# A change to a kernel

A Trainium2 kernel in raw Bass. Each change is traced through the code before it is run; then its result is given, and at the end why.

## The inputs

From the reference program:

~~~python
kernel_name = 'mk_lm_tower_d1_tok_ids512_r4_3669be'
~~~

The reference program's inputs, by name, type and shape:

~~~text
x: int32 [8, 512]
L0_tok_emb_weight: float32 [125, 128]
L0_tok_conv_weight: float32 [128, 1, 2]
L0_attn_init_states: float32 [4, 64]
L0_attn_A: float32 [64, 64]
L0_attn_B: float32 [128, 256]
L0_attn_C: float32 [256, 128]
L0_attn_D: float32 [128, 128]
L0_ffn_ln_g: float32 [128]
L0_ffn_ln_b: float32 [128]
L0_ffn_attn_w: float32 [128, 128]
L0_ffn_attn_b: float32 [128]
L0_ffn_gate_w: float32 [8, 128]
L0_ffn_fc1_w: float32 [8, 512, 128]
L0_ffn_fc1_b: float32 [8, 512]
L0_ffn_fc2_w: float32 [8, 128, 512]
L0_ffn_fc2_b: float32 [8, 128]
L0_ffn_next_w: float32 [128, 128]
L0_ffn_next_b: float32 [128]
~~~

## The kernel

This version passes the check below. Parts that the changes do not touch are left out, as marked.

~~~python
from contextlib import ExitStack
import concourse.bass as bass
import numpy as np
from concourse import mybir
ALU = mybir.AluOpType
ACT = mybir.ActivationFunctionType
AX = mybir.AxisListType
F32 = mybir.dt.float32
BF16 = mybir.dt.bfloat16
F32R = mybir.dt.float32r
I32 = mybir.dt.int32
P = 128
NB = 8
L = 512
T = 16
NCH = L // T
NG = 2
GB = NB // NG
VOC = 125
NH, DH = 4, 64
NP = NH * DH // P
CH = 128
NE, HID = 8, 512
HC = HID // P
TQ = P // NCH
NQ = T // TQ
EXT = T + 1
HALF = L // 2
QMAX = 127.0
EPS = 1e-5
ROUND = 12582912.0
E2 = float(np.exp(np.float32(2.0)))
NS = 2
LEVELS = NCH.bit_length() - 1
HID_SLOTS = 4
CORR_SLOTS = 4
DVE_ROUND = NB - 2
HT_SLOTS = 4
LAG = 4
PA_COLS = dict(a=P, at=P, b=NP * P, init=NP, ln_g=1, ln_b=1, attn_b=1, next_b=1,
               fc1_b=NE * HC, fc2_b=NE)
PC_COLS = dict(ident=P, iota=1, tile=NQ)
PB_COLS = dict(nw=CH, c=NP * CH, d=CH, attn=CH)
def spans(cols):
    out, at = {}, 0
    for name, n in cols.items():
        out[name] = slice(at, at + n)
        at += n
    return out, at
PA, PA_N = spans(PA_COLS)
PB, PB_N = spans(PB_COLS)
PC, PC_N = spans(PC_COLS)
def build(nc, ids, rows, emb, conv, pack_a, pack_b, pack_c, sel, fc1, fc2, out):
    with ExitStack() as ctx:
        def sb(name, shape, dt=F32):
            return ctx.enter_context(nc.sbuf_tensor(name, shape, dt))
        def sem(name):
            return ctx.enter_context(nc.semaphore(name))
        pa = sb("pa", [P, PA_N])
        pc = sb("pc", [P, PC_N])
# ... lines 61 to 64 left out
        with ExitStack() as embedding:
            def sb_embedding(name, shape, dt=F32):
                return embedding.enter_context(nc.sbuf_tensor(name, shape, dt))
            emb_w = sb_embedding("emb_w", [VOC, CH])
            conv_w = sb_embedding("conv_w", [P, 2 * CH])
            q_e = sb_embedding("q_e", [VOC, CH])
            q_c = sb_embedding("q_c", [P, 2 * CH])
            prod = sb_embedding("prod", [VOC, 2, CH])
            tab = sb_embedding("tab", [VOC, 2, 2, CH], BF16)
# ... lines 74 to 78 left out
        ones1 = sb("ones1", [1, P])
        neg_half = sb("neg_half", [P, 2 * NQ])
        inv_e = sb("inv_e", [P, 1])
        inv_c = sb("inv_c", [P, 1])
        warm = sb("warm", [1, 1])
        amax_e = sb("amax_e", [VOC, 1])
        amax_row = sb("amax_row", [1, 1])
        scale_e = sb("scale_e", [P, 1])
        scale_c = sb("scale_c", [P, 1])
        scale_h = sb("scale_h", [P, 1])
# ... lines 89 to 92 left out
        uT = sb("uT", [P, NB, T, NCH])
        with ExitStack() as scan_only:
            def sb_scan(name, shape):
                return scan_only.enter_context(nc.sbuf_tensor(name, shape, F32))
# ... lines 97 to 107 left out
        X = sb("X", [P, NG, NP * GB, T, NCH])
        corr = sb("corr", [P, CORR_SLOTS, NP * GB, NCH])
        E = sb("E", [P, NG, NP * GB, NCH])
# ... lines 111 to 118 left out
        with ExitStack() as early:
            def sb_early(name, shape, dt=F32):
                return early.enter_context(nc.sbuf_tensor(name, shape, dt))
            fc2_w = sb_early("fc2_w", [P, NE * HID])
            fc1_w = sb_early("fc1_w", [P, NE * HID])
            ids_i = sb_early("ids_i", [2 * NB, EXT * NCH // 2], I32)
            ids_b = sb_early("ids_b", [2 * NB, EXT * NCH // 2], BF16)
            rowsel = sb_early("rowsel", [2 * NB, 2 * NB, P], BF16)
            centre = sb_early("centre", [P, P])
            attn_g = sb_early("attn_g", [P, CH])
            sel_f = sb_early("sel_f", [NS * NQ * NH, NP * P])
# ... lines 130 to 135 left out
        bank = [ctx.enter_context(nc.psum_tensor(f"bank{n}", [P, 512], F32)) for n in range(8)]
        bank_rt = bank[4][0:NS * NQ * NH, 0:P]
        ident = pc[:, PC["ident"]]
        ld_ids, ld_emb, ld_pa, ld_pb = sem("ld_ids"), sem("ld_emb"), sem("ld_pa"), sem("ld_pb")
        ld_pc, ld_sel, ld_fc1, ld_fc2 = sem("ld_pc"), sem("ld_sel"), sem("ld_fc1"), sem("ld_fc2")
        sel_ready, v2_ready, ld_conv = sem("sel_ready"), sem("v2_ready"), sem("ld_conv")
        pool_const = sem("pool_const")
        pool_link, dve_link = sem("pool_link"), sem("dve_link")
        ids_ready, amax_e_ready, amax_row_ready, tab_ready = (
            sem("ids_ready"), sem("amax_e_ready"), sem("amax_row_ready"), sem("tab_ready"))
        attn_g_ready, scale_c_ready, q_c_ready = sem("attn_g_ready"), sem("scale_c_ready"), sem("q_c_ready")
        amax_t_done, amax_bc_done = sem("amax_t_done"), sem("amax_bc_done")
        idb_done, oh_ready, gat_done, h_ready = sem("idb_done"), sem("oh_ready"), sem("gat_done"), sem("h_ready")
        st1_ready, mv1_ready, rstd1_ready, u_ready = (
            sem("st1_ready"), sem("mv1_ready"), sem("rstd1_ready"), sem("u_ready"))
        u_act_ready = sem("u_act_ready")
        u_t_done, uT_ready = sem("u_t_done"), sem("uT_ready")
# ... lines 153 to 173 left out
        def powers(n0, n1):
            return pw[:, n0:n1 + 1, :].rearrange("p n m -> p (n m)")
# ... lines 176 to 191 left out
        N_POW = len(prep)
        N_PREP = N_POW + 1
        PARTS = ((0, 0), (1, 0), (0, 1))
        def step_of(n):
            return pw[:, T, :] if n == 0 else pk[:, n, :]
        def ks_src(g, lv):
            return E[:, g, :, 0:NCH - 2 ** lv]
        def ks_dst(g, lv):
            return E[:, g, :, 2 ** lv:NCH]
        def ks_bank(g, lv):
            n = NP * GB * (NCH - 2 ** lv)
            return bank[(2, 6)[g]][:, 0:n].rearrange("p (a k) -> p a k", a=NP * GB)
        def x_step(g, i):
            return X[:, g, :, i, :]
        def expert(b, half):
            return (2 * b + half) % NE
        G0_STEPS = (0, 0, 0, 0, 0, 1, 2, 3, 4, 6)
        U_DVE = (2, 2, 2, 2, 2, 4, 4, 4)
        PREP_ROUND = ((1, 0), (1, 0), (1, 0), (1, 1), (1, 1), (1, 2), (1, 1), (1, 1), (1, 1), (1, 0))
        FUSE_STEPS = (6, 7, 8, 9, 12, 13, 14, 15)
        FUSED_FRONT = len(FUSE_STEPS) * NP // HC
        WITH_SECOND = 8
        PLAN = (
# ... lines 215 to 219 left out
        def embed_round_steps(b):
            return range(sum(G0_STEPS[:b]), sum(G0_STEPS[:b + 1]))
        assert sum(map(sum, PREP_ROUND)) == N_POW
        def prep_tasks(b, after):
            first = sum(map(sum, PREP_ROUND[:b])) + (PREP_ROUND[b][0] if after else 0)
            return range(first, first + PREP_ROUND[b][after])
        def numbered(plan):
            done, out = dict(step=LEVELS + WITH_SECOND, doubling=0, fuse=FUSED_FRONT, second=0), []
            for names in plan:
                place = []
                for name in names:
                    place.append((name, done[name]))
                    done[name] += 1
                out.append(place)
            assert done == dict(step=T, doubling=LEVELS, fuse=NE, second=T)
            return out
        plan = numbered(PLAN)
        def scan_work(j, n):
            return plan[8 * (j + 3) + n]
        P2_BANKS = ((4, 5, 0, 1), (6, 7))
        def fuse_bank(e):
            return bank[(0 if e < FUSED_FRONT else 4) + e % 2]
        def second_bank(g, i):
            return bank[P2_BANKS[g][i % len(P2_BANKS[g])]][:, 0:NP * GB * NCH]
        def out_bank(b, half):
            if b == NB - 1:
                return bank[half]
            return bank[0 if b == NB - 3 else 7]
        def wait_low(engine, part):
            k = part - 8 * DVE_ROUND
            if k < 0:
                engine.wait_ge(hid_lo_ready, part + 1)
            elif k % 2 == 0:
                engine.wait_ge(hid_lo_ready, 8 * DVE_ROUND + k // 2 + 1)
            else:
                engine.wait_ge(hid_lo_dve, k // 2 + 1)
        with nc.Block() as block:
            @block.sync
            def _(sp):
                sp.dma_start(emb_w[:], emb).then_inc(ld_emb, 16)
                sp.dma_start(ids_i[:], ids).then_inc(ld_ids, 16)
                sp.dma_start(rowsel[:].rearrange("r j p -> r (j p)"), rows).then_inc(ld_ids, 16)
                sp.dma_start(pa[:], pack_a).then_inc(ld_pa, 16)
                sp.dma_start(pw[:, 1, :], pack_a[:, PA["a"]]).then_inc(ld_pa, 16)
                sp.dma_start(pb[:], pack_b).then_inc(ld_pb, 16)
                sp.dma_start(fc2_w[:].rearrange("p (e m) -> p e m", e=NE), fc2).then_inc(ld_fc2, 16)
                sp.dma_start(sel_f[:], sel).then_inc(ld_sel, 16)
                sp.dma_start(fc1_w[:], fc1).then_inc(ld_fc1, 16)
                for b in range(NB - 1):
                    sp.wait_ge(res_ready, b + 1)
                    sp.dma_start(out[b], res[:, b % 2, :]).then_inc(stored[b % 2], 16)
                for half in range(2):
                    b, s = NB - 1, slice(half * HALF, (half + 1) * HALF)
                    sp.wait_ge(res_ready, NB + half)
                    sp.dma_start(out[b][:, s], res[:, b % 2, s]).then_inc(stored[b % 2], 16)
                sp.wait_ge(stored[0], 16 * (NB // 2))
                sp.wait_ge(stored[1], 16 * (NB // 2 + 1))
            @block.gpsimd
            def _(pool):
                nc.gpsimd.memset(ones1[:], 1.0).then_inc(pool_const, 1)
                nc.gpsimd.memset(neg_half[:], -0.5).then_inc(pool_const, 1)
                link = [0]
                def chained(ins):
                    link[0] += 1
                    ins.then_inc(pool_link, 1)
                    pool.wait_ge(pool_link, link[0])
                pool.wait_ge(pool_const, 2)
                pool.wait_ge(ld_pa, 32)
                for g in range(NG):
                    for a in range(NP):
                        nc.gpsimd.tensor_copy(E[:, g, a * GB:(a + 1) * GB, 0],
                                              pa[:, PA["init"]][:, a:a + 1].broadcast_to([P, GB])).then_inc(init_ready, 1)
                for b in range(NB):
                    pool.wait_ge(mv1_ready, b + 1)
                    r = rstd1[:, b, :]
                    chained(nc.gpsimd.tensor_scalar(tmp1[:, 0, :], mv1[:, b, :, 1], EPS, None, ALU.add))
                    chained(nc.gpsimd.tensor_tensor(r, tmp1[:, 0, :], neg_half[:, 0:NQ], ALU.pow))
                    chained(nc.gpsimd.tensor_tensor(tmp1[:, 1, :], mv1[:, b, :, 0], r, ALU.mult))
                    nc.gpsimd.tensor_scalar(shift1[:, b, :], tmp1[:, 1, :], -1.0, None, ALU.mult).then_inc(rstd1_ready, 1)
                pool.wait_ge(ld_sel, 16)
                nc.gpsimd.tensor_copy(sel_r[:], sel_f[:]).then_inc(sel_ready, 1)
                for e in range(NE):
                    if e == 0:
                        pool.wait_ge(ld_fc1, 16)
                    s = slice(e * HID, (e + 1) * HID)
                    chained(nc.gpsimd.tensor_copy(fc1_p[0][:, s], fc1_w[:, s]))
                    nc.gpsimd.tensor_tensor(fc1_p[1][:, s], fc1_w[:, s], fc1_p[0][:, s].bitcast(F32),
                                            ALU.subtract).then_inc(fc1_split, 1)
                for j in range(-3, NB):
                    for n in range(8):
                        if 0 <= j < DVE_ROUND or (j >= DVE_ROUND and n % 2 == 0):
                            m, (half, c) = 8 * j + n, divmod(n, HC)
                            pool.wait_ge(hid_ready, m + 1)
                            if j >= 1:
                                pool.wait_ge(o_done, 2 * (j - 1) + half + 1)
                            nc.gpsimd.tensor_tensor(hid_p[1][:, half, c, :], hid_f[:, m % HID_SLOTS, :],
                                                    hid_p[0][:, half, c, :].bitcast(F32),
                                                    ALU.subtract).then_inc(hid_lo_ready, 1)
                        if j < 0:
                            for what, i in scan_work(j, n):
                                if what == "doubling":
                                    pool.wait_ge(ks_copied, i + 1)
                                    nc.gpsimd.tensor_tensor(ks_dst(1, i), ks_dst(1, i), corr[:, i % 2, :, 2 ** i:NCH],
                                                            ALU.add).then_inc(ks_ready[1], 1)
                                if what == "second":
                                    pool.wait_ge(corr_ready, i + 1)
                                    nc.gpsimd.tensor_tensor(x_step(1, i), x_step(1, i), corr[:, i % CORR_SLOTS],
                                                            ALU.add).then_inc(x2_ready[1], 1)
                        b = j + 2
                        if n == 3 and 0 <= b < NB:
                            pool.wait_ge(v2_ready, b + 1)
                            nc.gpsimd.tensor_tensor(rstd2[:, b, :, :].rearrange("p s q -> p (s q)"),
                                                    spread2[:, b % 2, :, :].rearrange("p s q -> p (s q)"), neg_half[:],
                                                    ALU.pow).then_inc(rstd2_ready, 1)
            @block.scalar
            def _(act):
                act.dma_start(conv_w[:], conv[0:1, :].broadcast_to([P, 2 * CH])).then_inc(ld_conv, 16)
                act.dma_start(pc[:], pack_c).then_inc(ld_pc, 16)
                act.wait_ge(pool_const, 1)
                nc.scalar.activation(warm[:], ones1[0:1, 0:1], ACT.Gelu)
                def copy_out_prep(t):
                    act.wait_ge(prep_done, t + 1)
                    src = bank[4 + t % 2]
                    if t < N_POW:
                        dst = prep[t][0]
                        nc.scalar.activation(dst, src[:, 0:dst.shape[1]], ACT.Copy).then_inc(prep_ready, 1)
                    else:
                        nc.scalar.activation(attn_m[:], src[:, P:P + CH], ACT.Copy)
                        nc.scalar.activation(attn_c[:], src[:, 0:1], ACT.Identity, bias=pa[:, PA["attn_b"]])
                        nc.scalar.activation(out_c[:], src[:, 1:1 + NE], ACT.Identity,
                                             bias=pa[:, PA["next_b"]]).then_inc(prep_ready, 1)
                def copy_fused(e):
                    act.wait_ge(fused_done, e + 1)
                    nc.scalar.activation(out_p[0][:, e, :], fuse_bank(e)[:], ACT.Copy).then_inc(fused_ready, 1)
                def copy_step(g, i):
                    for a in range(NP):
                        act.wait_ge(step_done[g], NP * i + a + 1)
                        src = bank[6 + a][:, 0:GB * NCH].rearrange("p (b k) -> p b k", k=NCH)
                        s = slice(a * GB, (a + 1) * GB)
                        nc.scalar.activation(X[:, g, s, i, :], src, ACT.Copy).then_inc(x_ready[g], 1)
                        if i == T - 1:
                            nc.scalar.activation(E[:, g, s, 1:NCH], src[:, :, 0:NCH - 1],
                                                 ACT.Copy).then_inc(ends_ready[g], 1)
                act.wait_ge(ld_pa, 32)
                for b in range(NB + 2):
                    if b < NB:
                        act.wait_ge(gat_done, b + 1)
                        if b == 0:
                            act.wait_ge(tab_ready, 1)
                        nc.scalar.activation(h[:, b, :], bank[2][:], ACT.Relu, scale=scale_h[:]).then_inc(h_ready, 1)
                    for t in prep_tasks(b, 0):
                        copy_out_prep(t)
                    if b >= 2:
                        act.wait_ge(u_t_done, b - 1)
                        nc.scalar.activation(uT[:, b - 2, :, :].rearrange("p i k -> p (i k)"), bank[3][:],
                                             ACT.Copy).then_inc(uT_ready, 1)
                    for t in prep_tasks(b, 1):
                        copy_out_prep(t)
                    if 1 <= b <= NB and U_DVE[b - 1] < NQ:
                        act.wait_ge(rstd1_ready, b)
                        if b == 1:
                            act.wait_ge(h_ready, 1)
                        if b >= 3:
                            act.wait_ge(u_t_done, b - 2)
# ... lines 384 to 477 left out
            def _(dve):
                link = [0]
                def chained(ins):
                    link[0] += 1
                    ins.then_inc(dve_link, 1)
                    dve.wait_ge(dve_link, link[0])
                dve.wait_ge(ld_emb, 16)
                nc.vector.tensor_reduce(amax_e[:], emb_w[:], AX.X, ALU.max,
                                        apply_absolute_value=True).then_inc(amax_e_ready, 1)
                dve.wait_ge(ld_conv, 16)
                chained(nc.vector.tensor_reduce(scale_c[:], conv_w[:], AX.X, ALU.max, apply_absolute_value=True))
                nc.vector.tensor_scalar(scale_c[:], scale_c[:], 1.0 / QMAX, None, ALU.mult).then_inc(scale_c_ready, 1)
                dve.wait_ge(amax_t_done, 1)
                nc.vector.tensor_reduce(amax_row[:], bank[6][0:1, 0:VOC], AX.X, ALU.max).then_inc(amax_row_ready, 1)
                dve.wait_ge(scale_c_ready, 1)
                chained(nc.vector.reciprocal(inv_c[:], scale_c[:]))
                chained(nc.vector.tensor_scalar(q_c[:], conv_w[:], inv_c[:], None, ALU.mult))
                nc.vector.tensor_scalar(q_c[:], q_c[:], ROUND, -ROUND, ALU.add, ALU.add).then_inc(q_c_ready, 1)
                dve.wait_ge(ld_ids, 32)
                nc.vector.tensor_scalar(ids_b[:], ids_i[:], -1.0, float(VOC - 1), ALU.max, ALU.min).then_inc(ids_ready, 1)
                dve.wait_ge(amax_bc_done, 1)
                chained(nc.vector.tensor_scalar(scale_e[:], bank[7][:, 0:1], 1.0 / QMAX, None, ALU.mult))
                chained(nc.vector.reciprocal(inv_e[:], scale_e[:]))
                chained(nc.vector.tensor_scalar(q_e[:], emb_w[:], inv_e[0:VOC, :], None, ALU.mult))
                chained(nc.vector.tensor_scalar(q_e[:], q_e[:], ROUND, -ROUND, ALU.add, ALU.add))
                dve.wait_ge(q_c_ready, 1)
                for tap in range(2):
                    last = nc.vector.tensor_tensor(prod[:, tap, :], q_e[:], q_c[0:VOC, tap * CH:(tap + 1) * CH], ALU.mult)
                chained(last)
                chained(nc.vector.tensor_copy(tab[:, 0], prod[:]))
                nc.vector.tensor_tensor(scale_h[:], scale_e[:], scale_c[:], ALU.mult)
                nc.vector.tensor_tensor(tab[:, 1], prod[:], tab[:, 0], ALU.subtract).then_inc(tab_ready, 1)
                def one_hot(b):
                    for s in range(2):
                        n = 2 * b + s
                        dve.wait_ge(idb_done, n + 1)
                        if b >= 2:
                            dve.wait_ge(gat_done, b - 1)
                        w = EXT * NCH // 2
                        nc.vector.tensor_scalar(onehot[:, b % 2, s * w:(s + 1) * w], bank[n % 2][0:VOC, 0:w],
                                                pc[0:VOC, PC["iota"]], None, ALU.is_equal).then_inc(oh_ready, 1)
                def statistics(b, st, st_ready, mv, mv_ready):
                    for q in range(NQ):
                        last = nc.vector.bn_stats(st[:, b % 2, q, :], h[:, b, q * CH:(q + 1) * CH])
                    last.then_inc(st_ready, 1)
                    dve.wait_ge(st_ready, b + 1)
                    for q in range(NQ):
                        last = nc.vector.bn_aggr(mv[:, b, q, :], st[:, b % 2, q, :])
                    last.then_inc(mv_ready, 1)
                dve.wait_ge(ld_pc, 16)
                one_hot(0)
                one_hot(1)
                for b in range(NB + 1):
                    if b + 2 < NB:
                        one_hot(b + 2)
                    if b < NB:
                        dve.wait_ge(h_ready, b + 1)
                        statistics(b, st1, st1_ready, mv1, mv1_ready)
                    if b >= 1:
# ... lines 537 to 544 left out
                        last.then_inc(u_ready, 1)
                dve.wait_ge(ld_pb, 16)
                dve.wait_ge(ld_pa, 32)
                nc.vector.tensor_scalar(attn_g[:], pb[:, PB["attn"]], pa[:, PA["ln_g"]], None,
                                        ALU.mult).then_inc(attn_g_ready, 1)
                dve.wait_ge(ld_pc, 16)
                nc.vector.tensor_scalar(centre[:], ident, -1.0 / CH, None, ALU.add).then_inc(centre_ready, 1)
                def ks_add(lv):
                    dve.wait_ge(ks_done[0], lv + 1)
                    nc.vector.tensor_tensor(ks_dst(0, lv), ks_dst(0, lv), ks_bank(0, lv), ALU.add).then_inc(ks_ready[0], 1)
                def p2_add(i):
                    dve.wait_ge(p2_done[0], i + 1)
                    src = second_bank(0, i).rearrange("p (a k) -> p a k", k=NCH)
                    nc.vector.tensor_tensor(x_step(0, i), x_step(0, i), src, ALU.add).then_inc(x2_ready[0], 1)
                def fused_lo(e):
                    dve.wait_ge(fused_ready, e + 1)
                    nc.vector.tensor_tensor(out_p[1][:, e, :], fuse_bank(e)[:], out_p[0][:, e, :].bitcast(F32),
                                            ALU.subtract).then_inc(fused_lo_ready, 1)
                dve.wait_ge(gat_done, NB)
                dve.wait_ge(rstd1_ready, NB)
                dve.wait_ge(u_t_done, NB)
# ... lines 566 to 573 left out
                def scan_part(j, places):
                    for n in places:
                        for what, i in scan_work(j, n):
                            if what == "fuse":
                                fused_lo(i)
# ... lines 579 to 592 left out
                for j in range(-3, NB + 1):
# ... lines 594 to 673 left out
                    if j >= 1:
# ... lines 675 to 680 left out
                        for n, s in enumerate(halves):
# ... lines 682 to 684 left out
                            nc.vector.tensor_tensor(
                                res[:, o % 2, :].rearrange(view, s=2, i=T)[:, s],
                                gel[:, o % 2, :].rearrange(view, s=2, i=T)[:, s],
                                hT[:, o % HT_SLOTS, :].rearrange("p (i s k) -> p s i k", s=2, i=T)[:, s],
                                ALU.add).then_inc(res_ready, 1)
                    b = j + 2
                    if 0 <= b < NB:
# ... lines 692 to 701 left out
            def _(pe):
                mm = nc.tensor.matmul
                def prepare(t):
                    if t >= 2:
                        pe.wait_ge(prep_ready, t - 1)
                    dst = bank[4 + t % 2]
                    if t < N_POW:
                        out_, lhs, rhs, need = prep[t]
                        if need > max(t - 1, 0):
                            pe.wait_ge(prep_ready, need)
                        last = mm(dst[:, 0:out_.shape[1]], lhs, rhs, start=True, stop=True)
                    else:
                        pe.wait_ge(ld_pb, 16)
                        mm(dst[:, 0:1], pb[:, PB["attn"]], pa[:, PA["ln_b"]], start=True, stop=True)
                        mm(dst[:, 1:1 + NE], pb[:, PB["nw"]], pa[:, PA["fc2_b"]], start=True, stop=True)
                        pe.wait_ge(centre_ready, 1)
                        pe.wait_ge(attn_g_ready, 1)
                        last = mm(dst[:, P:P + CH], centre[:], attn_g[:], start=True, stop=True)
                    last.then_inc(prep_done, 1)
                def fuse_piece(e, c):
                    if c == 0:
                        if e == 0:
                            pe.wait_ge(ld_fc2, 16)
                            pe.wait_ge(ld_pb, 16)
                            pe.wait_ge(oh_ready, 2 * NB)
                        if e == FUSED_FRONT:
                            pe.wait_ge(x2_ready[0], T)
                            pe.wait_ge(rT_ready, 1)
                        if e >= 2:
                            pe.wait_ge(fused_lo_ready, e - 1)
                    last = mm(fuse_bank(e)[:, c * CH:(c + 1) * CH], fc2_w[:, e * HID + c * P:e * HID + (c + 1) * P],
                              pb[:, PB["nw"]], start=True, stop=True)
                    if c == HC - 1:
                        last.then_inc(fused_done, 1)
                def fuse(e):
                    for c in range(HC):
                        fuse_piece(e, c)
                def spread_ids(b):
                    for s in range(2):
                        n = 2 * b + s
                        if n >= 2:
                            pe.wait_ge(oh_ready, n - 1)
                        mm(bank[n % 2][:, 0:EXT * NCH // 2], rowsel[:, n, :], ids_b[:], start=True,
                           stop=True).then_inc(idb_done, 1)
                def gather(b):
                    pe.wait_ge(oh_ready, 2 * b + 2)
                    if b >= 1:
                        pe.wait_ge(h_ready, b)
                    for q in range(NQ):
                        for n, (tap, part) in enumerate([(0, 0), (0, 1), (1, 0), (1, 1)]):
                            at = (q * TQ + tap) * NCH
                            last = mm(bank[2][:, q * CH:(q + 1) * CH], onehot[:, b % 2, at:at + P], tab[:, part, tap, :],
                                      start=(n == 0), stop=(n == 3))
                    last.then_inc(gat_done, 1)
                def transpose_u(b):
                    pe.wait_ge(u_ready, b + 1)
                    pe.wait_ge(u_act_ready, sum(n < NQ for n in U_DVE[:b + 1]))
                    if b >= 1:
                        pe.wait_ge(uT_ready, b)
                    for q in range(NQ):
                        s = slice(q * CH, (q + 1) * CH)
                        last = nc.tensor.transpose(bank[3][:, s], u[:, b % 2, s], ident)
                    last.then_inc(u_t_done, 1)
                def scan_step(g, i):
                    if i == 0:
                        pe.wait_ge(uT_ready, GB * (g + 1))
                    w = GB * NCH
                    for a in range(NP):
                        if i >= 1:
                            pe.wait_ge(x_ready[g], NP * (i - 1) + a + 1)
                        elif g == 1:
                            pe.wait_ge(ends_ready[0], a + 1)
                        last = mm(bank[6 + a][:, 0:w], pa[:, PA["b"]][:, a * P:(a + 1) * P],
                                  uT[:, g * GB:(g + 1) * GB, i, :], start=True, stop=(i == 0))
                        if i >= 1:
                            last = mm(bank[6 + a][:, 0:w], a1, X[:, g, a * GB:(a + 1) * GB, i - 1, :],
                                      start=False, stop=True)
                        last.then_inc(step_done[g], 1)
                        if g == 0 and i in FUSE_STEPS:
                            fuse_piece(*divmod(FUSE_STEPS.index(i) * NP + a, HC))
                def ks_step(g, lv):
                    if lv == 0:
                        pe.wait_ge(init_ready, NG * NP)
                        pe.wait_ge(ends_ready[g], NP)
                        pe.wait_ge(prep_ready, N_POW)
                        pe.wait_ge(h_ready, NB)
                    else:
                        pe.wait_ge(ks_ready[g], lv)
                    mm(ks_bank(g, lv), step_of(lv), ks_src(g, lv), start=True, stop=True).then_inc(ks_done[g], 1)
                def second_pass(g, i):
                    if i == 0:
                        pe.wait_ge(ks_ready[g], LEVELS)
                        pe.wait_ge(prep_ready, N_PREP)
                        pe.wait_ge(fused_lo_ready, FUSED_FRONT)
                        pe.wait_ge(ends_ready[g], NP)
                    if i >= len(P2_BANKS[g]):
                        pe.wait_ge((x2_ready[0], corr_ready)[g], i + 1 - len(P2_BANKS[g]))
                    mm(second_bank(g, i), a1 if i == 0 else pw[:, i + 1, :],
                       E[:, g, :, :].rearrange("p a k -> p (a k)"), start=True, stop=True).then_inc(p2_done[g], 1)
                pe.wait_ge(ld_pc, 16)
                pe.wait_ge(amax_e_ready, 1)
                nc.tensor.transpose(bank[6][0:1, 0:VOC], amax_e[:], ident[0:VOC, 0:VOC]).then_inc(amax_t_done, 1)
                pe.wait_ge(pool_const, 2)
                pe.wait_ge(amax_row_ready, 1)
                mm(bank[7][:, 0:1], ones1[:], amax_row[:], start=True, stop=True).then_inc(amax_bc_done, 1)
                pe.wait_ge(ids_ready, 1)
                spread_ids(0)
                spread_ids(1)
                pe.wait_ge(ld_pa, 32)
                for b in range(NB + 2):
                    if b == 0:
                        pe.wait_ge(tab_ready, 1)
                    if b < NB:
                        gather(b)
                    if b + 2 < NB:
                        spread_ids(b + 2)
                    for t in prep_tasks(b, 0):
                        prepare(t)
                    if b >= 2:
# ... lines 821 to 833 left out
                def transpose_x(b):
                    g, bb = divmod(b, GB)
                    pe.wait_ge(x2_ready[g], T)
                    for a in range(NP):
                        if b >= 1:
                            pe.wait_ge(xh_ready, 2 * (b - 1) + a + 1)
                        for q in range(NQ):
                            last = nc.tensor.transpose(bank[a][:, q * P:(q + 1) * P],
                                                       X[:, g, a * GB + bb, q * TQ:(q + 1) * TQ, :].rearrange("p i k -> p (i k)"),
                                                       ident)
                        last.then_inc(xt_done, 1)
                def transpose_r(b):
                    pe.wait_ge(rs_ready, b + 1)
                    if b == 0:
                        pe.wait_ge(x2_ready[0], T)
                    elif b == 1:
                        pe.wait_ge(fused_lo_ready, NE - 1)
                    else:
                        pe.wait_ge(xa_ready, b - 1)
                    nc.tensor.transpose(bank_rt, r_s[:, b % 2, :, :].rearrange("p s n -> p (s n)"),
                                        ident).then_inc(rt_done, 1)
                def spread_r(b):
                    pe.wait_ge(rT_ready, b + 1)
                    pe.wait_ge(sel_ready, 1)
                    pe.wait_ge(amax_ready, b + 1)
                    for a in range(NP):
                        mm(bank[a][:], sel_r[:, a * P:(a + 1) * P], r_T[:, b % 2, :], start=True,
                           stop=True).then_inc(R_done, 1)
# ... lines 862 to 875 left out
                def transpose_h(b):
                    pe.wait_ge(h2_ready, b + 1)
                    pe.wait_ge(rT_ready, min(b + 2, NB))
                    if b == NB - 1:
                        pe.wait_ge(xa_ready, b)
                    for q in range(NQ):
                        s = slice(q * CH, (q + 1) * CH)
                        last = nc.tensor.transpose(bank[4][:, s], h[:, b, s], ident)
                    last.then_inc(h_t_done, 1)
                def attn(b):
                    pe.wait_ge(hT_ready, b + 1)
                    for q in range(NQ):
                        s = slice(q * CH, (q + 1) * CH)
                        last = mm(bank[4][:, s], hT[:, b % HT_SLOTS, s], attn_m[:], start=True, stop=True)
                    last.then_inc(attn_done, 1)
                def transpose_xa(b):
                    pe.wait_ge(xa_ready, b + 1)
                    if b == 0:
                        pe.wait_ge(uT_ready, NB)
                    else:
                        pe.wait_ge(xaT_lo_ready, b)
                    for q in range(NQ):
                        s = slice(q * CH, (q + 1) * CH)
                        last = nc.tensor.transpose(bank[3][:, s], xa[:, s], ident)
                    last.then_inc(xa_t_done, 1)
# ... lines 901 to 984 left out
def kernel(x, L0_tok_emb_weight, L0_tok_conv_weight, L0_attn_init_states, L0_attn_A, L0_attn_B, L0_attn_C,
           L0_attn_D, L0_ffn_ln_g, L0_ffn_ln_b, L0_ffn_attn_w, L0_ffn_attn_b, L0_ffn_gate_w, L0_ffn_fc1_w,
           L0_ffn_fc1_b, L0_ffn_fc2_w, L0_ffn_fc2_b, L0_ffn_next_w, L0_ffn_next_b):
    import concourse.bacc as bacc
    from concourse.bass_utils import run_bass_kernel_spmd
    import ml_dtypes
    f = lambda a: np.asarray(a)
    ids = f(x).reshape(NB, NCH, T).transpose(0, 2, 1)
    before = np.full((NB, 1, NCH), -1, ids.dtype)
    before[:, 0, 1:] = ids[:, T - 1, :-1]
    ids = np.concatenate([before, ids], 1).reshape(2 * NB, EXT * NCH // 2)
    def diag(a):
        out = np.zeros((P, P), a.dtype)
        out[:DH, :DH] = a
        out[DH:, DH:] = a
        return out
    A = f(L0_attn_A)
# ... lines 1002 to 1006 left out
    pack_a = np.concatenate([parts[n] for n in PA_COLS], 1)
    parts = dict(nw=f(L0_ffn_next_w).T, c=f(L0_attn_C).reshape(NP, P, CH).transpose(1, 0, 2).reshape(P, NP * CH),
                 d=f(L0_attn_D), attn=f(L0_ffn_attn_w).T)
    pack_b = np.concatenate([parts[n] for n in PB_COLS], 1)
    tile = np.zeros((P, NQ), np.float32)
    rows = tile[:NS * NQ * NH].reshape(NS, NQ, NH, NQ)
    sel = np.zeros((NS, NQ, NH, NP, 2, DH), np.float32)
# ... lines 1014 to 1017 left out
    pack_c = np.concatenate([np.eye(P, dtype=np.float32), np.arange(P, dtype=np.float32)[:, None], tile], 1)
    arrays = dict(
        ids=ids, emb=f(L0_tok_emb_weight), conv=f(L0_tok_conv_weight)[:, 0, :].T.reshape(1, 2 * CH),
        pack_a=pack_a, pack_b=pack_b, sel=sel.reshape(NS * NQ * NH, NP * P),
        pack_c=pack_c, rows=np.repeat(np.eye(2 * NB, dtype=ml_dtypes.bfloat16), P, 1),
        fc1=f(L0_ffn_fc1_w).transpose(2, 0, 1).reshape(P, NE * HID),
        fc2=f(L0_ffn_fc2_w).transpose(1, 0, 2))
    arrays = {n: np.ascontiguousarray(a) for n, a in arrays.items()}
    nc = bacc.Bacc("TRN2", target_bir_lowering=False, num_devices=1)
    args = {n: nc.dram_tensor(f"in_{n}", a.shape, mybir.dt.from_np(a.dtype), kind="ExternalInput").ap()
            for n, a in arrays.items()}
    out = nc.dram_tensor("out", (NB, P, L), F32, kind="ExternalOutput").ap()
    build(nc, out=out, **args)
# ... lines 1031 to 1034 left out
~~~

## The check

Each version is built for the chip and then run in the instruction-level simulator with its race detector on. The run must end, and the outputs must be finite and agree with the reference within bounds. A version can fail by a data race, a semaphore race, a deadlock, NaN or inf, wrong values, a read of memory that it has not written, or a refusal by the build. The simulator fills memory that was never written with NaN and refuses most reads of bytes that still belong to an earlier tile.

## Change 1, to the kernel above

~~~diff
--- before.py
+++ after.py
@@ -50,7 +50,7 @@
 PA, PA_N = spans(PA_COLS)
 PB, PB_N = spans(PB_COLS)
 PC, PC_N = spans(PC_COLS)
-def build(nc, ids, rows, emb, conv, pack_a, pack_b, pack_c, sel, fc1, fc2, out):
+def build(nc, ids, emb, conv, pack_a, pack_b, pack_c, sel, fc1, fc2, out):
     with ExitStack() as ctx:
         def sb(name, shape, dt=F32):
             return ctx.enter_context(nc.sbuf_tensor(name, shape, dt))
@@ -67,7 +67,7 @@
                 return embedding.enter_context(nc.sbuf_tensor(name, shape, dt))
             emb_w = sb_embedding("emb_w", [VOC, CH])
             conv_w = sb_embedding("conv_w", [P, 2 * CH])
-            q_e = sb_embedding("q_e", [VOC, CH])
+            rounded = sb_embedding("rounded", [VOC, CH])
             q_c = sb_embedding("q_c", [P, 2 * CH])
             prod = sb_embedding("prod", [VOC, 2, CH])
             tab = sb_embedding("tab", [VOC, 2, 2, CH], BF16)
@@ -82,7 +82,7 @@
         inv_c = sb("inv_c", [P, 1])
         warm = sb("warm", [1, 1])
         amax_e = sb("amax_e", [VOC, 1])
-        amax_row = sb("amax_row", [1, 1])
+        amax_all = sb("amax_all", [P, 1])
         scale_e = sb("scale_e", [P, 1])
         scale_c = sb("scale_c", [P, 1])
         scale_h = sb("scale_h", [P, 1])
@@ -121,9 +121,7 @@
                 return early.enter_context(nc.sbuf_tensor(name, shape, dt))
             fc2_w = sb_early("fc2_w", [P, NE * HID])
             fc1_w = sb_early("fc1_w", [P, NE * HID])
-            ids_i = sb_early("ids_i", [2 * NB, EXT * NCH // 2], I32)
-            ids_b = sb_early("ids_b", [2 * NB, EXT * NCH // 2], BF16)
-            rowsel = sb_early("rowsel", [2 * NB, 2 * NB, P], BF16)
+            ids_i = sb_early("ids_i", [VOC, NB, EXT * NCH], I32)
             centre = sb_early("centre", [P, P])
             attn_g = sb_early("attn_g", [P, CH])
             sel_f = sb_early("sel_f", [NS * NQ * NH, NP * P])
@@ -141,11 +139,10 @@
         sel_ready, v2_ready, ld_conv = sem("sel_ready"), sem("v2_ready"), sem("ld_conv")
         pool_const = sem("pool_const")
         pool_link, dve_link = sem("pool_link"), sem("dve_link")
-        ids_ready, amax_e_ready, amax_row_ready, tab_ready = (
-            sem("ids_ready"), sem("amax_e_ready"), sem("amax_row_ready"), sem("tab_ready"))
+        amax_e_ready, tab_ready = sem("amax_e_ready"), sem("tab_ready")
         attn_g_ready, scale_c_ready, q_c_ready = sem("attn_g_ready"), sem("scale_c_ready"), sem("q_c_ready")
-        amax_t_done, amax_bc_done = sem("amax_t_done"), sem("amax_bc_done")
-        idb_done, oh_ready, gat_done, h_ready = sem("idb_done"), sem("oh_ready"), sem("gat_done"), sem("h_ready")
+        amax_t_done = sem("amax_t_done")
+        oh_ready, gat_done, h_ready = sem("oh_ready"), sem("gat_done"), sem("h_ready")
         st1_ready, mv1_ready, rstd1_ready, u_ready = (
             sem("st1_ready"), sem("mv1_ready"), sem("rstd1_ready"), sem("u_ready"))
         u_act_ready = sem("u_act_ready")
@@ -236,6 +233,10 @@
         plan = numbered(PLAN)
         def scan_work(j, n):
             return plan[8 * (j + 3) + n]
+        def gather_bank(b):
+            return bank[(2, 0)[b % 2]]
+        def u_t_bank(b):
+            return bank[1 if b % 2 == 1 and b < 6 else 3]
         P2_BANKS = ((4, 5, 0, 1), (6, 7))
         def fuse_bank(e):
             return bank[(0 if e < FUSED_FRONT else 4) + e % 2]
@@ -257,10 +258,11 @@
             @block.sync
             def _(sp):
                 sp.dma_start(emb_w[:], emb).then_inc(ld_emb, 16)
-                sp.dma_start(ids_i[:], ids).then_inc(ld_ids, 16)
-                sp.dma_start(rowsel[:].rearrange("r j p -> r (j p)"), rows).then_inc(ld_ids, 16)
+                sp.dma_start(ids_i[:, 0, :], ids[0:1, :].broadcast_to([VOC, EXT * NCH])).then_inc(ld_ids, 16)
                 sp.dma_start(pa[:], pack_a).then_inc(ld_pa, 16)
                 sp.dma_start(pw[:, 1, :], pack_a[:, PA["a"]]).then_inc(ld_pa, 16)
+                for b in range(1, NB):
+                    sp.dma_start(ids_i[:, b, :], ids[b:b + 1, :].broadcast_to([VOC, EXT * NCH])).then_inc(ld_ids, 16)
                 sp.dma_start(pb[:], pack_b).then_inc(ld_pb, 16)
                 sp.dma_start(fc2_w[:].rearrange("p (e m) -> p e m", e=NE), fc2).then_inc(ld_fc2, 16)
                 sp.dma_start(sel_f[:], sel).then_inc(ld_sel, 16)
@@ -366,12 +368,12 @@
                         act.wait_ge(gat_done, b + 1)
                         if b == 0:
                             act.wait_ge(tab_ready, 1)
-                        nc.scalar.activation(h[:, b, :], bank[2][:], ACT.Relu, scale=scale_h[:]).then_inc(h_ready, 1)
+                        nc.scalar.activation(h[:, b, :], gather_bank(b)[:], ACT.Relu, scale=scale_h[:]).then_inc(h_ready, 1)
                     for t in prep_tasks(b, 0):
                         copy_out_prep(t)
                     if b >= 2:
                         act.wait_ge(u_t_done, b - 1)
-                        nc.scalar.activation(uT[:, b - 2, :, :].rearrange("p i k -> p (i k)"), bank[3][:],
+                        nc.scalar.activation(uT[:, b - 2, :, :].rearrange("p i k -> p (i k)"), u_t_bank(b - 2)[:],
                                              ACT.Copy).then_inc(uT_ready, 1)
                     for t in prep_tasks(b, 1):
                         copy_out_prep(t)
@@ -487,35 +489,30 @@
                 dve.wait_ge(ld_conv, 16)
                 chained(nc.vector.tensor_reduce(scale_c[:], conv_w[:], AX.X, ALU.max, apply_absolute_value=True))
                 nc.vector.tensor_scalar(scale_c[:], scale_c[:], 1.0 / QMAX, None, ALU.mult).then_inc(scale_c_ready, 1)
-                dve.wait_ge(amax_t_done, 1)
-                nc.vector.tensor_reduce(amax_row[:], bank[6][0:1, 0:VOC], AX.X, ALU.max).then_inc(amax_row_ready, 1)
                 dve.wait_ge(scale_c_ready, 1)
                 chained(nc.vector.reciprocal(inv_c[:], scale_c[:]))
-                chained(nc.vector.tensor_scalar(q_c[:], conv_w[:], inv_c[:], None, ALU.mult))
-                nc.vector.tensor_scalar(q_c[:], q_c[:], ROUND, -ROUND, ALU.add, ALU.add).then_inc(q_c_ready, 1)
-                dve.wait_ge(ld_ids, 32)
-                nc.vector.tensor_scalar(ids_b[:], ids_i[:], -1.0, float(VOC - 1), ALU.max, ALU.min).then_inc(ids_ready, 1)
-                dve.wait_ge(amax_bc_done, 1)
-                chained(nc.vector.tensor_scalar(scale_e[:], bank[7][:, 0:1], 1.0 / QMAX, None, ALU.mult))
+                chained(nc.vector.tensor_scalar(q_c[:], conv_w[:], inv_c[:], ROUND, ALU.mult, ALU.add))
+                nc.vector.tensor_scalar(q_c[:], q_c[:], -ROUND, None, ALU.add).then_inc(q_c_ready, 1)
+                dve.wait_ge(amax_t_done, 1)
+                chained(nc.vector.tensor_reduce(amax_all[:], bank[6][:, 0:VOC], AX.X, ALU.max))
+                chained(nc.vector.tensor_scalar(scale_e[:], amax_all[:], 1.0 / QMAX, None, ALU.mult))
                 chained(nc.vector.reciprocal(inv_e[:], scale_e[:]))
-                chained(nc.vector.tensor_scalar(q_e[:], emb_w[:], inv_e[0:VOC, :], None, ALU.mult))
-                chained(nc.vector.tensor_scalar(q_e[:], q_e[:], ROUND, -ROUND, ALU.add, ALU.add))
+                chained(nc.vector.tensor_scalar(rounded[:], emb_w[:], inv_e[0:VOC, :], ROUND, ALU.mult, ALU.add))
                 dve.wait_ge(q_c_ready, 1)
-                for tap in range(2):
-                    last = nc.vector.tensor_tensor(prod[:, tap, :], q_e[:], q_c[0:VOC, tap * CH:(tap + 1) * CH], ALU.mult)
-                chained(last)
-                chained(nc.vector.tensor_copy(tab[:, 0], prod[:]))
+                both = rounded[:].unsqueeze(1).broadcast_to([VOC, 2, CH])
+                q_taps = q_c[0:VOC, :].rearrange("p (t c) -> p t c", t=2)
+                nc.vector.scalar_tensor_tensor(out=prod[:], in0=both, scalar=-ROUND, in1=q_taps,
+                                               op0=ALU.add, op1=ALU.mult)
+                chained(nc.vector.scalar_tensor_tensor(out=tab[:, 0], in0=both, scalar=-ROUND, in1=q_taps,
+                                                       op0=ALU.add, op1=ALU.mult))
                 nc.vector.tensor_tensor(scale_h[:], scale_e[:], scale_c[:], ALU.mult)
                 nc.vector.tensor_tensor(tab[:, 1], prod[:], tab[:, 0], ALU.subtract).then_inc(tab_ready, 1)
                 def one_hot(b):
-                    for s in range(2):
-                        n = 2 * b + s
-                        dve.wait_ge(idb_done, n + 1)
-                        if b >= 2:
-                            dve.wait_ge(gat_done, b - 1)
-                        w = EXT * NCH // 2
-                        nc.vector.tensor_scalar(onehot[:, b % 2, s * w:(s + 1) * w], bank[n % 2][0:VOC, 0:w],
-                                                pc[0:VOC, PC["iota"]], None, ALU.is_equal).then_inc(oh_ready, 1)
+                    dve.wait_ge(ld_ids, 16 * NB if b else 16)
+                    if b >= 2:
+                        dve.wait_ge(gat_done, b - 1)
+                    nc.vector.tensor_scalar(onehot[:, b % 2, :], ids_i[:, b, :], float(VOC - 1),
+                                            pc[0:VOC, PC["iota"]], ALU.min, ALU.is_equal).then_inc(oh_ready, 1)
                 def statistics(b, st, st_ready, mv, mv_ready):
                     for q in range(NQ):
                         last = nc.vector.bn_stats(st[:, b % 2, q, :], h[:, b, q * CH:(q + 1) * CH])
@@ -526,10 +523,9 @@
                     last.then_inc(mv_ready, 1)
                 dve.wait_ge(ld_pc, 16)
                 one_hot(0)
-                one_hot(1)
                 for b in range(NB + 1):
-                    if b + 2 < NB:
-                        one_hot(b + 2)
+                    if b + 1 < NB:
+                        one_hot(b + 1)
                     if b < NB:
                         dve.wait_ge(h_ready, b + 1)
                         statistics(b, st1, st1_ready, mv1, mv1_ready)
@@ -723,7 +719,8 @@
                         if e == 0:
                             pe.wait_ge(ld_fc2, 16)
                             pe.wait_ge(ld_pb, 16)
-                            pe.wait_ge(oh_ready, 2 * NB)
+                            pe.wait_ge(h_ready, NB)
+                            pe.wait_ge(uT_ready, 6)
                         if e == FUSED_FRONT:
                             pe.wait_ge(x2_ready[0], T)
                             pe.wait_ge(rT_ready, 1)
@@ -736,31 +733,26 @@
                 def fuse(e):
                     for c in range(HC):
                         fuse_piece(e, c)
-                def spread_ids(b):
-                    for s in range(2):
-                        n = 2 * b + s
-                        if n >= 2:
-                            pe.wait_ge(oh_ready, n - 1)
-                        mm(bank[n % 2][:, 0:EXT * NCH // 2], rowsel[:, n, :], ids_b[:], start=True,
-                           stop=True).then_inc(idb_done, 1)
                 def gather(b):
-                    pe.wait_ge(oh_ready, 2 * b + 2)
-                    if b >= 1:
-                        pe.wait_ge(h_ready, b)
+                    pe.wait_ge(oh_ready, b + 1)
+                    if b >= 2:
+                        pe.wait_ge(h_ready, b - 1)
                     for q in range(NQ):
                         for n, (tap, part) in enumerate([(0, 0), (0, 1), (1, 0), (1, 1)]):
                             at = (q * TQ + tap) * NCH
-                            last = mm(bank[2][:, q * CH:(q + 1) * CH], onehot[:, b % 2, at:at + P], tab[:, part, tap, :],
+                            last = mm(gather_bank(b)[:, q * CH:(q + 1) * CH], onehot[:, b % 2, at:at + P], tab[:, part, tap, :],
                                       start=(n == 0), stop=(n == 3))
                     last.then_inc(gat_done, 1)
                 def transpose_u(b):
                     pe.wait_ge(u_ready, b + 1)
                     pe.wait_ge(u_act_ready, sum(n < NQ for n in U_DVE[:b + 1]))
-                    if b >= 1:
+                    if b >= 6:
                         pe.wait_ge(uT_ready, b)
+                    elif b >= 2:
+                        pe.wait_ge(uT_ready, b - 1)
                     for q in range(NQ):
                         s = slice(q * CH, (q + 1) * CH)
-                        last = nc.tensor.transpose(bank[3][:, s], u[:, b % 2, s], ident)
+                        last = nc.tensor.transpose(u_t_bank(b)[:, s], u[:, b % 2, s], ident)
                     last.then_inc(u_t_done, 1)
                 def scan_step(g, i):
                     if i == 0:
@@ -800,21 +792,14 @@
                        E[:, g, :, :].rearrange("p a k -> p (a k)"), start=True, stop=True).then_inc(p2_done[g], 1)
                 pe.wait_ge(ld_pc, 16)
                 pe.wait_ge(amax_e_ready, 1)
-                nc.tensor.transpose(bank[6][0:1, 0:VOC], amax_e[:], ident[0:VOC, 0:VOC]).then_inc(amax_t_done, 1)
-                pe.wait_ge(pool_const, 2)
-                pe.wait_ge(amax_row_ready, 1)
-                mm(bank[7][:, 0:1], ones1[:], amax_row[:], start=True, stop=True).then_inc(amax_bc_done, 1)
-                pe.wait_ge(ids_ready, 1)
-                spread_ids(0)
-                spread_ids(1)
+                nc.tensor.transpose(bank[6][:, 0:VOC], amax_e[:].broadcast_to([VOC, P]),
+                                    ident[0:VOC, 0:VOC]).then_inc(amax_t_done, 1)
                 pe.wait_ge(ld_pa, 32)
                 for b in range(NB + 2):
                     if b == 0:
                         pe.wait_ge(tab_ready, 1)
                     if b < NB:
                         gather(b)
-                    if b + 2 < NB:
-                        spread_ids(b + 2)
                     for t in prep_tasks(b, 0):
                         prepare(t)
                     if b >= 2:
@@ -987,12 +972,11 @@
            L0_ffn_fc1_b, L0_ffn_fc2_w, L0_ffn_fc2_b, L0_ffn_next_w, L0_ffn_next_b):
     import concourse.bacc as bacc
     from concourse.bass_utils import run_bass_kernel_spmd
-    import ml_dtypes
     f = lambda a: np.asarray(a)
     ids = f(x).reshape(NB, NCH, T).transpose(0, 2, 1)
     before = np.full((NB, 1, NCH), -1, ids.dtype)
     before[:, 0, 1:] = ids[:, T - 1, :-1]
-    ids = np.concatenate([before, ids], 1).reshape(2 * NB, EXT * NCH // 2)
+    ids = np.concatenate([before, ids], 1).reshape(NB, EXT * NCH)
     def diag(a):
         out = np.zeros((P, P), a.dtype)
         out[:DH, :DH] = a
@@ -1019,11 +1003,11 @@
     arrays = dict(
         ids=ids, emb=f(L0_tok_emb_weight), conv=f(L0_tok_conv_weight)[:, 0, :].T.reshape(1, 2 * CH),
         pack_a=pack_a, pack_b=pack_b, sel=sel.reshape(NS * NQ * NH, NP * P),
-        pack_c=pack_c, rows=np.repeat(np.eye(2 * NB, dtype=ml_dtypes.bfloat16), P, 1),
+        pack_c=pack_c,
         fc1=f(L0_ffn_fc1_w).transpose(2, 0, 1).reshape(P, NE * HID),
         fc2=f(L0_ffn_fc2_w).transpose(1, 0, 2))
     arrays = {n: np.ascontiguousarray(a) for n, a in arrays.items()}
-    nc = bacc.Bacc("TRN2", target_bir_lowering=False, num_devices=1)
+    nc = bacc.Bacc("TRN2", target_bir_lowering=False, num_devices=1, dynamic_dma_scratch_size=1024)
     args = {n: nc.dram_tensor(f"in_{n}", a.shape, mybir.dt.from_np(a.dtype), kind="ExternalInput").ap()
             for n, a in arrays.items()}
     out = nc.dram_tensor("out", (NB, P, L), F32, kind="ExternalOutput").ap()
~~~

### Trace

1. The hunks in order.
 - `build` loses `rows`.
 - `q_e` becomes `rounded`. `amax_row` [1,1] becomes `amax_all` [P,1].
 - `ids_i` grows to [VOC, NB, 544] int32; `ids_b` and `rowsel` go.
 - Semaphores `ids_ready`, `amax_row_ready`, `amax_bc_done`, `idb_done` go.
 - `gather_bank` alternates banks 2 and 0; `u_t_bank` gives bank 1 for b = 1, 3, 5, else bank 3.
 - SP queue: one ids DMA, two `ld_pa` DMAs, then seven ids DMAs, all eight ids DMAs on `ld_ids`.
 - ACT reads the new banks.
 - DVE: fused quantisation, `scalar_tensor_tensor` for `prod` and `tab[:, 0]`, and `one_hot` straight from `ids_i`.
 - PE: fuse, gather and transpose_u waits change; `spread_ids` goes; the amax transpose is broadcast.
 - Host: ids reshaped to (8, 544), `rows` dropped, `dynamic_dma_scratch_size=1024`.

2. Space. Per partition `ids_i` is 8·544·4 = 17408 bytes, against 1088 + 544 + 4096 = 5728 removed, a growth of 11680 bytes. The scratch is cut to 1024; the Trainium skill gives 16 KiB as the usual SWDGE carveout. Several allocations are left out, so no total can be formed. The printed kernel issues DMAs only from SP and ACT, which need no software ring.

3. Is the ids content right? Host row b holds 17 blocks of 32 values: formerly two rows of 272 per batch, now one row of 544. `ids[b:b + 1, :].broadcast_to([VOC, EXT * NCH])` puts that row on 125 partitions. The comparison is min(id, 124) == iota. Ids of -1 match no iota value 0..124, as with the old clamp at -1. The int32 values are converted to fp32 exactly. The operands are an fp32 immediate and an fp32 [P,1] pointer, both legal for VectorE.

4. Who orders the ids loads against `one_hot`? The writers:
`sp.dma_start(ids_i[:, 0, :], ...).then_inc(ld_ids, 16)` and, for b = 1..7, `sp.dma_start(ids_i[:, b, :], ...).then_inc(ld_ids, 16)`.
The reader: `dve.wait_ge(ld_ids, 16 * NB if b else 16)`.
For b = 1 to 7 the wait is 128, the full total of eight DMAs, so it closes. For b = 0 the wait is 16, while seven further DMAs add to the same semaphore.

5. Does anything hold DMA 1 back until DMA 0 has landed? SP issues emb, ids 0, pa, pw, ids 1, ids 2 and so on, with no `wait_ge` between them. The first SP wait is `sp.wait_ge(res_ready, b + 1)`, after all loads. Being earlier in the queue is only issue order: the Trainium skill says of DMA that completion is not FIFO per issuing engine, and that two DMAs in flight sharing one semaphore let a later one's early increments fill an earlier one's count.

6. Numbers for that wait. The destination's slowest dim is 125; the largest k up to 16 dividing 125 is 5 if the source carries 125 too. By the skill's HWDGE rule the sequencer then posts 16 − 5 = 11 at once. Ids 0 gives 11, ids 1 gives another 11, so 22 is at least 16 before any row need have landed. Even if each DMA posted 16 at completion, ids 1 finishing first would meet the wait.

7. Could another wait on DVE cover ids 0 before `one_hot(0)`? DVE passes `ld_emb`, `ld_conv`, `amax_t_done`, `scale_c_ready`, `q_c_ready` and `ld_pc`. The first is the emb DMA, others are ACT queue loads or engine work; none comes after completion of ids 0. The suspicion stands: the wait of 16 can be met by different increments. The old code waited `dve.wait_ge(ld_ids, 32)` for both of its DMAs, the whole total. `stored[b % 2]` splits the output DMAs of adjacent batches over two semaphores.

8. Gather banks. `gather(b)` with b ≥ 2 waits `h_ready` ≥ b−1, i.e. the ACT read of b−2, the last user of that bank. b = 2: 1; b = 7: 6. `oh_ready` ≥ b+1 matches one increment per batch. `onehot[:, b % 2]` is rewritten after `gat_done` ≥ b−1, which is gather b−2. Closed.

9. Transposes of u. b = 0 uses bank 3, b = 1 bank 1. b = 2 waits `uT_ready` 1 (b = 0 copied), b = 3 waits 2, b = 5 waits 4 (b = 3 copied). b = 6 on bank 3 waits 6, covering b = 4; b = 7 waits 7. Front fuse uses banks 0 and 1: `h_ready` NB frees bank 0 after gather 7, and `uT_ready` 6 frees bank 1 after u 5. Bank 2 for `ks_bank` is covered by `h_ready` NB. Closed.

10. Amax path. The transpose input `amax_e[:].broadcast_to([VOC, P])` is 125 × 128 with identity 125 × 125, giving bank 6 [128, 125]; each row is the full set of maxima. DVE waits `amax_t_done`, reduces to `amax_all` [128,1], chained into `scale_e` and `inv_e`. This is the same maximum that the ones-matmul had spread. PE drops `pool_const`, and no longer reads `ones1`; ACT still waits for it.

11. Quantisation. conv·inv + ROUND is stored in fp32, then −ROUND gives `q_c`. `rounded` keeps the offset, and (rounded − ROUND)·q_taps yields the former product. Both `scalar_tensor_tensor` inputs start at partition 0. `prod` has no wait of its own, but `chained` waits for the later instruction on the strict FIFO VectorE queue before `tab[:, 1]` reads it. `tab_ready` follows the `scale_h` write.

12. Progress. DVE issues `one_hot(0)`, then `one_hot(1)` at b = 0, and `one_hot(2)` needs only `gat_done` 1; PE's gather 0 needs `oh_ready` 1 and `tab_ready`. No cycle shows. Late reuse of the early region is in left-out lines and is not judged.

13. Weighing. Banks, arithmetic and counts close. The one fault is `ld_ids` ≥ 16 against eight unordered DMAs; it follows from the code and not from a particular schedule. The unordered read of `ids_i[:, 0, :]` is its consequence, a data race ranked second. The forecast is a semaphore race at `one_hot(0)`; the remaining doubt is whether the detector treats one queue's DMAs as ordered.

Verdict before the run: it fails with a semaphore race (chance of passing: 17 in 100).

### Result

The version failed with a semaphore race.

~~~text
SemaphoreRace: DVE (I-1143) waits for semaphore $100 ld_ids >= 16, which can be met by SP (I-53) (incremented it to 16) and also by SP (I-62) (incremented it to 128): on hardware the wait may pass after either.
~~~

## Trying a fix

Steps 4 to 7 found this fault: DVE's wait `ld_ids >= 16` in `one_hot(0)` is I-1143. The message's SP I-53 at 16 fits the row-0 load, I-62 at 128 the last row's. Row 0 needs its own semaphore; the other seven rows total 112.

~~~diff
--- before.py
+++ after.py
@@ -139,4 +139,5 @@
         sel_ready, v2_ready, ld_conv = sem("sel_ready"), sem("v2_ready"), sem("ld_conv")
         pool_const = sem("pool_const")
+        ld_ids0 = sem("ld_ids0")
         pool_link, dve_link = sem("pool_link"), sem("dve_link")
         amax_e_ready, tab_ready = sem("amax_e_ready"), sem("tab_ready")
@@ -259,5 +260,5 @@
             def _(sp):
                 sp.dma_start(emb_w[:], emb).then_inc(ld_emb, 16)
-                sp.dma_start(ids_i[:, 0, :], ids[0:1, :].broadcast_to([VOC, EXT * NCH])).then_inc(ld_ids, 16)
+                sp.dma_start(ids_i[:, 0, :], ids[0:1, :].broadcast_to([VOC, EXT * NCH])).then_inc(ld_ids0, 16)
                 sp.dma_start(pa[:], pack_a).then_inc(ld_pa, 16)
                 sp.dma_start(pw[:, 1, :], pack_a[:, PA["a"]]).then_inc(ld_pa, 16)
@@ -509,5 +510,8 @@
                 nc.vector.tensor_tensor(tab[:, 1], prod[:], tab[:, 0], ALU.subtract).then_inc(tab_ready, 1)
                 def one_hot(b):
-                    dve.wait_ge(ld_ids, 16 * NB if b else 16)
+                    if b == 0:
+                        dve.wait_ge(ld_ids0, 16)
+                    else:
+                        dve.wait_ge(ld_ids, 16 * (NB - 1))
                     if b >= 2:
                         dve.wait_ge(gat_done, b - 1)
~~~

`ld_ids0` has one DMA and a wait for 16; `ld_ids` has seven and a wait for 112, so each wait counts its semaphore's whole total. The four deleted semaphores leave room for one. The main risk is a second fault behind the first, such as reuse of the enlarged `ids_i` space in left-out lines; the printed bank waits close, so a pass is likely. Chance of passing: 88 in 100.

The patched version passed the check.

The run passes, so the race on `ld_ids` is gone and no second fault shows in the simulator; the patched version was not run on a chip. The patch cures the fault: `ld_ids0` has one load and a wait for 16, `ld_ids` seven loads and a wait for 112. It gives up nothing of the change, since `one_hot(1)` already waited for every row. The risk named in left-out lines was a guess that the run did not bear out.

## Why change 1 failed

The DMA page of the Trainium skill decides: completion is not FIFO per issuing engine, and DMAs in flight that share a semaphore can fill each other's count. A later row's increment was ordered neither after the wait nor after row 0's increments. Before the change, a wait for the full total of both loads protected these lines.

A run on a chip could go wrong: the page reports stale reads on trn2 from such sharing, and here `one_hot(0)` could read row 0 before it lands. Not run on a chip.

The trace in hindsight. The trace's forecast was right. Steps 4, 5 and 7 decided it and hold. The engine count of 5 in step 6 was conditional on the source's access pattern and was not needed. The result settles step 13's doubt: the checker does not take the increments of these loads as ordered by the queue that they share. The data race ranked second, on `ids_i[:, 0, :]`, does not show in the patched version, whose `ld_ids0` counts that load alone. Steps 2 and 12 left space and late reuse of the early region to left-out lines; the patched version builds and runs with the same buffers, in the simulator.

To carry over. When several DMAs share one semaphore, check that every wait asks for the full total of the DMAs that may have been issued by then. A wait for fewer needs a semaphore of its own, or later DMAs that are issued only after that wait or after the counted DMAs have landed.
